# A change to a kernel

A Trainium2 kernel in Tile for eight cores. Each change is traced through the code before it is run; then its result is given, and at the end why.

## The inputs

From the reference program:

~~~python
kernel_name = 'mk_prb_d1_jaxref_r8_327a07'
_drawn_inputs = setup_float32
def setup_float32(seed: int=0):
    np.random.seed(seed)
    _w = jnp.asarray
    def _L0_attn_setup():
        import jax, jax.numpy as jnp
        import numpy as np
        D = 128
        K_LOW1 = D // 4
        K_LOW2 = D // 4
        def mix_precision_matmul(x, w):
            d = x.shape[-1]
            w1 = w[:K_LOW1]
            wh = w[K_LOW1:d - K_LOW2]
            w2 = w[d - K_LOW2:]
            y1 = jnp.matmul(x[..., :K_LOW1].astype(jnp.float16), w1.astype(jnp.float16)).astype(jnp.float32)
            yh = jnp.matmul(x[..., K_LOW1:d - K_LOW2], wh)
            y2 = jnp.matmul(x[..., d - K_LOW2:].astype(jnp.float16), w2.astype(jnp.float16)).astype(jnp.float32)
            return y1 + yh + y2
        key = jax.random.key(0)
        k1, k2, k3, k4 = jax.random.split(key, 4)
        B, N, d = (8, 256, D)
        x = jax.random.normal(k1, (B, N, d), dtype=jnp.float32)
        weight_qkv = jax.random.normal(k2, (d, 3 * d), dtype=jnp.float32) * d ** (-0.5)
        out_w = jax.random.normal(k3, (d, d), dtype=jnp.float32) * d ** (-0.5)
        out_b = jax.random.normal(k4, (d,), dtype=jnp.float32) * 0.01
        return {'x': x, 'weight_qkv': weight_qkv, 'out_w': out_w, 'out_b': out_b}
    _L0_attn_in = _L0_attn_setup()
    def _L0_ffn_setup():
        import jax, jax.numpy as jnp
        import numpy as np
        B, T = (2, 256)
        D_MODEL, D_HIDDEN = (128, 256)
        N_EXPERTS, TOP_K = (8, 2)
        N_TOKENS = B * T
        CAPACITY = 2 * N_TOKENS * TOP_K // N_EXPERTS
        key = jax.random.key(0)
        k_x, k_rw, k_w, k_v, k_o = jax.random.split(key, 5)
        x = jax.random.normal(k_x, (B, T, D_MODEL), jnp.float32)
        router_w = jax.random.normal(k_rw, (N_EXPERTS, D_MODEL), jnp.float32) * D_MODEL ** (-0.5)
        router_b = jnp.zeros((N_EXPERTS,), jnp.float32)
        W = jax.random.normal(k_w, (N_EXPERTS, D_MODEL, D_HIDDEN), jnp.float32) * D_MODEL ** (-0.5)
        V = jax.random.normal(k_v, (N_EXPERTS, D_MODEL, D_HIDDEN), jnp.float32) * D_MODEL ** (-0.5)
        W_out = jax.random.normal(k_o, (N_EXPERTS, D_HIDDEN, D_MODEL), jnp.float32) * D_HIDDEN ** (-0.5)
        return {'x': x, 'router_w': router_w, 'router_b': router_b, 'W': W, 'V': V, 'W_out': W_out}
    _L0_ffn_in = _L0_ffn_setup()
    _d = {'L0_attn_x': _L0_attn_in['x'], 'L0_attn_weight_qkv': _L0_attn_in['weight_qkv'], 'L0_attn_out_w': _L0_attn_in['out_w'], 'L0_attn_out_b': _L0_attn_in['out_b'], 'L0_ffn_router_w': _L0_ffn_in['router_w'], 'L0_ffn_router_b': _L0_ffn_in['router_b'], 'L0_ffn_W': _L0_ffn_in['W'], 'L0_ffn_V': _L0_ffn_in['V'], 'L0_ffn_W_out': _L0_ffn_in['W_out']}
    _x0 = _d['L0_attn_x']
    _d['L0_attn_x'] = jax.random.normal(jax.random.fold_in(jax.random.key(0), 1), (4, 1024, 128), dtype=_x0.dtype)
    del _x0
    return _d
def setup_float32(seed=0):
    import zlib
    import numpy as np
    out = dict(_drawn_inputs(seed))
    spreads = {'L0_ffn_router_b': (0.0, 0.1)}
    factors = {'L0_attn_out_b': 5.679}
    for name, (base, spread) in spreads.items():
        noise = np.random.default_rng([zlib.crc32(name.encode()), seed]).standard_normal(out[name].shape)
        drawn = base * np.exp(spread * noise) if base else spread * noise
        out[name] = jnp.asarray(drawn.astype(out[name].dtype))
    for name, factor in factors.items():
        out[name] = (out[name] * factor).astype(out[name].dtype)
    return out
def setup_inputs():
    return {k: jnp.asarray(v).astype(jnp.bfloat16) for k, v in setup_float32(0).items()}
~~~

## The kernel

This version passes the check below.

~~~python
from contextlib import ExitStack
from concourse import mybir
import concourse.bass as bass
A = mybir.AluOpType
AF = mybir.ActivationFunctionType
X = mybir.AxisListType.X
ET = mybir.EngineType
BF = mybir.dt.bfloat16
F32 = mybir.dt.float32
I32 = mybir.dt.int32
I16 = mybir.dt.int16
U16 = mybir.dt.uint16
ALL = [list(range(8))]
def input_shard_spec():
    e = ("core_a", "core_b", "hbm")
    return {
        "L0_attn_x": (("core_a", "core_b"), None, None),
        "L0_ffn_W": (e, None, None),
        "L0_ffn_V": (e, None, None),
        "L0_ffn_W_out": (e, None, None),
    }
def kernel(tc, ins, outs):
    nc = tc.nc
    xf = ins["L0_attn_x"].rearrange("b t d -> (b t) d")
    out = outs[0].rearrange("b t d -> (b t) d")
    xd = nc.dram_tensor("xn_rows", [4096, 144], I16)
    nc.scalar.preload_act_table_set("natural_log_exp_and_others")
    with tc.manual_schedule(engines={ET.PE, ET.Activation, ET.DVE, ET.Pool}), tc.sbuf_pool(name="sb", bufs=1) as sb, tc.psum_pool(name="ps", bufs=1) as ps, ExitStack() as stack:
        def S(shape, dtype=BF, name=None, **k):
            return sb.tile(shape, dtype, name=name, **k)
        def P(shape, dtype, name, tag, bufs):
            return ps.tile(shape, dtype, name=name, tag=tag, bufs=bufs)
        MTp = S([128, 192], name="MTp")
        MT = MTp[:, 32:64]
        MR = S([128, 8, 16], F32, name="MR")
        TL = S([128, 8, 2], F32, name="TL")
        YAs = [S([128, 8, 128], name=f"YA{h}") for h in range(2)]
        every = S([128, 8, 4, 128], name="every")
        nc.vector.memset(MTp[:], 0.0)
        cc = stack.enter_context(
            tc.collective(
                replica_groups=ALL,
                shared_outs=[MT, MR[:], TL[:], YAs[0][:], YAs[1][:], every[:], xd[:, :]],
                sems=13,
            )
        )
        sems = iter(list(cc.sems))
        def send(dst, src, acquire, **kw):
            recv = next(sems)
            inc = cc.remote_dma_broadcast_einops(dst, src, remote_sem=recv, **kw)
            cc.wait_inc(recv, inc, acquire=[acquire])
        x_sb = S([128, 8, 128], name="x_sb")
        xv = xf[:, :].rearrange("(j p) d -> p j d", p=128)
        nc.sync.dma_start(out=x_sb[:], in_=xv)
        rw_sb = S([128, 128], name="rw_sb")
        rb_bc = S([128, 8], name="rb_bc")
        wqkv = S([128, 384], name="wqkv")
        ow = S([128, 128], name="ow")
        w_e = S([128, 2, 256], name="w_e")
        wo_e = S([128, 2, 128], name="wo_e")
        nc.vector.memset(rw_sb[:], 0.0)
        nc.scalar.dma_start(out=rw_sb[0:8, :], in_=ins["L0_ffn_router_w"][:, :])
        nc.scalar.dma_start(out=rb_bc[:], in_=ins["L0_ffn_router_b"][:].partition_broadcast(128))
        nc.scalar.dma_start(out=wqkv[:], in_=ins["L0_attn_weight_qkv"][:, :])
        nc.scalar.dma_start(out=ow[:], in_=ins["L0_attn_out_w"][:, :])
        pid = nc.sync.partition_id()
        x_q = S([128, 4, 128], name="x_q")
        nc.sync.dma_start(out=w_e[:, 0, :], in_=ins["L0_ffn_W"][0, :, :])
        nc.sync.dma_start(out=w_e[:, 1, :], in_=ins["L0_ffn_V"][0, :, :])
        nc.sync.dma_start(out=wo_e[:], in_=ins["L0_ffn_W_out"][0, :, :].rearrange("(h p) d -> p h d", p=128))
        nc.sync.dma_start(out=x_q[:], in_=xf[bass.ds((pid % 2) * 512, 512), :].rearrange("(p i) d -> p i d", i=4))
        Wvo = S([128, 128], name="Wvo")
        nc.sync.dma_start(out=Wvo[127:128, :], in_=ins["L0_attn_out_b"][:].unsqueeze(0))
        def half(t, off, j):
            return t[:, bass.ds(off, 4), :][:, j, :]
        def xo(off, j):
            return half(x_sb, off, j)
        def xs(off, j):
            return half(x_sb, off, j)
        ident = S([128, 128], name="ident")
        U = S([128, 128], name="U")
        SL = S([128, 128], name="SL")
        ones = S([128, 128], name="ones")
        nc.vector.memset(ones[:], 1.0)
        eps = S([128, 1], F32, name="eps")
        nc.vector.memset(eps[:], 1e-5)
        xnT = S([128, 8, 128], name="xnT")
        nc.vector.memset(xnT[:].bitcast(I32), 0x3F803F80)
        NM = S([128, 4, 128], name="NM")
        nc.vector.memset(NM[:], 0.0)
        p_t = nc.tensor.partition_id()
        o_t = nc.tensor.snap((p_t % 2) * 4)
        p_v = nc.vector.partition_id()
        o_v = nc.vector.snap((p_v % 2) * 4)
        h_v = nc.vector.snap(4 - (p_v % 2) * 4)
        s_v = nc.vector.snap((p_v // 2) * 2 + (1 - p_v % 2))
        p_a = nc.scalar.partition_id()
        o_a = nc.scalar.snap((p_a % 2) * 4)
        nc.gpsimd.affine_select(
            out=ident[:], in_=ones[:], compare_op=A.is_equal, fill=0.0, base=0, pattern=[[-1, 128]], channel_multiplier=1
        )
        last = S([128, 128], name="last")
        nc.gpsimd.affine_select(
            out=last[:], in_=ones[:], compare_op=A.is_equal, fill=0.0, base=-127, pattern=[[0, 128]], channel_multiplier=1
        )
        Rm = S([128, 128], name="Rm")
        nc.vector.tensor_tensor(Rm[:], ident[:], last[:], A.subtract)
        it32 = S([128, 2, 2], I32, name="it32")
        itf = S([128, 1], F32, name="itf")
        nc.gpsimd.iota(it32[:, 0, :], pattern=[[0, 2]], base=0, channel_multiplier=1)
        p_g = nc.gpsimd.partition_id()
        o_g = nc.gpsimd.snap((p_g % 2) * 4)
        h_g = nc.gpsimd.snap(4 - (p_g % 2) * 4)
        s_g = nc.gpsimd.snap((p_g // 2) * 2 + (1 - p_g % 2))
        io8 = S([128, 2, 8, 4], U16, name="io8")
        nc.gpsimd.iota(io8[:], pattern=[[0, 2], [1, 8], [0, 4]], base=0, channel_multiplier=0)
        CS = S([128, 128], name="CS")
        nc.gpsimd.memset(CS[:, 0:1], 0.0)
        nc.gpsimd.memset(CS[:, 32:128], 4.0)
        nc.gpsimd.affine_select(
            out=U[:], in_=ones[:], compare_op=A.is_ge, fill=0.0, base=0, pattern=[[1, 128]], channel_multiplier=-1
        )
        nc.gpsimd.affine_select(
            out=SL[:], in_=ones[:], compare_op=A.is_gt, fill=0.0, base=0, pattern=[[-1, 128]], channel_multiplier=1
        )
        io256 = S([128, 256], BF, name="io256")
        nc.gpsimd.iota(io256[:], pattern=[[1, 256]], base=0, channel_multiplier=0, allow_small_or_imprecise_dtypes=True)
        iop = S([128, 2], F32, name="iop")
        nc.gpsimd.iota(iop[:], pattern=[[128, 2]], base=0, channel_multiplier=1, allow_small_or_imprecise_dtypes=True)
        shift = S([128, 8], F32, name="shift")
        nc.gpsimd.iota(shift[:], pattern=[[-512, 8]], base=-3328, channel_multiplier=0, allow_small_or_imprecise_dtypes=True)
        Dsb = S([128, 130], name="Dsb")
        nc.gpsimd.memset(Dsb[:, 129:130], 128.0)
        Vs = S([128, 8, 132], name="Vs")
        nc.gpsimd.memset(Vs[:, :, 128:129], 1.0)
        xg = S([128, 2, 144], I16, name="xg")
        nc.gpsimd.memset(xg[:], 0.0)
        ioq = S([128, 4, 128], BF, name="ioq")
        nc.gpsimd.iota(
            ioq[:], pattern=[[1, 4], [4, 128]], base=-256, channel_multiplier=0, allow_small_or_imprecise_dtypes=True
        )
        nc.vector.tensor_scalar(it32[:, 1, 0:1], it32[:, 0, 0:1], 3, None, A.bitwise_and)
        nc.vector.tensor_scalar(itf[:], it32[:, 1, 0:1], 0.0, None, A.is_equal)
        nc.vector.tensor_scalar(Dsb[:, 128:129], itf[:], -3968.0, 1024.0, A.mult, A.add)
        def warm(n, tag="s", bufs=2):
            w_ps = P([128, 4, 128], F32, f"warm{len(warms)}", tag, bufs)
            warms.append(w_ps)
            for _ in range(n):
                nc.tensor.matmul(
                    w_ps[:], lhsT=ones[:], rhs=ones[:].unsqueeze(1).to_broadcast([128, 4, 128]), start=True, stop=True
                )
        warms = []
        warm(4)
        MR0 = S([128, 8, 16], F32, name="MR0")
        nc.vector.memset(MR0[:], 0.0)
        regs = S([128, 4], F32, name="regs")
        nc.vector.tensor_copy(regs[:, 0:1], half(xnT, h_v, 0)[:, 0:1])
        nc.vector.tensor_copy(regs[:, 1:2], MR0[:, bass.ds(s_v, 1), :].rearrange("p a b -> p (a b)")[:, 0:1])
        st = S([128, 4, 6], F32, name="st")
        mr = S([128, 4, 4], F32, name="mr")
        lnv = S([128, 4], F32, name="lnv")
        nmean = S([128, 4], F32, name="nmean")
        for j in range(4):
            nc.vector.bn_stats(st[:, j, :], xo(o_v, j))
        for j in range(4):
            nc.vector.bn_aggr(mr[:, j, 0:2], st[:, j, :])
        xt_ps = P([128, 4, 128], BF, "xt_ps", "st", 2)
        for j in range(4):
            nc.tensor.transpose(xt_ps[:, j, :], xo(o_t, j), ident[:])
        xT = S([128, 4, 128], name="xT")
        nc.scalar.copy(xT[:], xt_ps[:])
        rwt_ps = P([128, 128], BF, "rwt_ps", "pv", 1)
        nc.tensor.transpose(rwt_ps[:], rw_sb[:], ident[:])
        warm(2)
        rwT = S([128, 8], name="rwT")
        nc.scalar.copy(rwT[:], rwt_ps[:, 0:8])
        nc.scalar.activation(lnv[:], mr[:, :, 1], AF.Ln, bias=eps[:, 0:1])
        nc.scalar.activation(mr[:, :, 2], lnv[:], AF.Exp, scale=-0.5)
        nc.scalar.preload_act_table_set("exp_and_others")
        nc.vector.tensor_scalar(nmean[:], mr[:, :, 0], -1.0, None, A.mult)
        nc.gpsimd.tensor_tensor(mr[:, :, 3], nmean[:], mr[:, :, 2], A.mult)
        send(MR[:], mr[:].rearrange("p j k -> p (j k)"), MR[:], repeat="R p f -> S p R f")
        sw_ps = P([128, 8], F32, "sw_ps", "s", 2)
        nc.tensor.matmul(sw_ps[:], lhsT=ones[:], rhs=rwT[:], start=True, stop=True)
        lg_ps = P([128, 4, 8], F32, "lg_ps", "m", 1)
        for j in range(4):
            nc.tensor.matmul(lg_ps[:, j, :], lhsT=xT[:, j, :], rhs=rwT[:], start=True, stop=True)
        t0 = S([128, 4, 8], F32, name="t0")
        dl = S([128, 4, 8], F32, name="dl")
        nc.vector.tensor_tensor(
            t0[:], sw_ps[:].unsqueeze(1).to_broadcast([128, 4, 8]), mr[:, :, 0].unsqueeze(2).to_broadcast([128, 4, 8]), A.mult
        )
        nc.vector.tensor_tensor(dl[:], lg_ps[:, 0:4, :], t0[:], A.subtract)
        xr = S([128, 4, 144], I16, name="xr")
        mx = S([128, 4, 8], F32, name="mx")
        mi = S([128, 4, 8], U16, name="mi")
        def lg(j):
            return xr[:, j, 128:144].bitcast(F32)
        def xn(j):
            return xr[:, j, 0:128].bitcast(BF)
        nc.vector.tensor_tensor(dl[:], dl[:], mr[:, :, 2].unsqueeze(2).to_broadcast([128, 4, 8]), A.mult)
        nc.vector.tensor_tensor(
            xr[:, :, 128:144].bitcast(F32), dl[:], rb_bc[:].unsqueeze(1).to_broadcast([128, 4, 8]), A.add
        )
        for j in range(4):
            nc.vector.max(mx[:, j, :], lg(j))
        for j in range(4):
            nc.vector.max_index(mi[:, j, :], mx[:, j, :], lg(j))
        eq = S([128, 2, 8, 4], name="eq")
        nc.vector.tensor_tensor(
            eq[:].rearrange("p k e j -> p e k j"),
            io8[:].rearrange("p k e j -> p e k j"),
            mi[:, :, 0:2].rearrange("p j k -> p k j").unsqueeze(1).to_broadcast([128, 8, 2, 4]),
            A.is_equal,
        )
        mask = S([128, 8, 4], name="mask")
        nc.vector.tensor_tensor(mask[:], eq[:, 0, :, :], eq[:, 1, :, :], A.add)
        xdv = xd[:, :].rearrange("(j r p) d -> j r p d", j=4, r=8)
        def send_row(j):
            dst = xdv[j].rearrange("r p d -> p r d")
            send(dst, xr[:, j, :], dst, repeat="R p f -> S p R f")
        xsn = S([128, 4, 128], name="xsn")
        def sibling(eng, j, off, core):
            m = MR[:, bass.ds(core, 1), :].rearrange("p a b -> p (a b)")[:, 4 * j + 2 : 4 * j + 4]
            eng.tensor_scalar(xsn[:, j, :], xs(off, j), m[:, 0:1], m[:, 1:2], A.mult, A.add)
        for j in (0, 3):
            nc.gpsimd.tensor_scalar(xn(j), xo(o_g, j), mr[:, j, 2:3], mr[:, j, 3:4], A.mult, A.add)
        send_row(0)
        sibling(nc.gpsimd, 2, h_g, s_g)
        send(MT, mask[:].rearrange("p e j -> p (e j)"), MT, rearrange="R p (S j) -> S p (R j)")
        wt_ps = P([128, 4, 128], F32, "wt_ps", "st", 2)
        for k in range(3):
            nc.tensor.matmul(wt_ps[:, k, :], lhsT=wqkv[:, 128 * k : 128 * k + 128], rhs=Rm[:], start=True, stop=True)
        nc.tensor.matmul(wt_ps[:, 3, :], lhsT=ow[:], rhs=ident[:], start=True, stop=True)
        warm(2)
        wT = S([128, 4, 128], name="wT")
        nc.scalar.copy(wT[:], wt_ps[:])
        for j in range(1, 3):
            nc.scalar.activation(xn(j), xo(o_a, j), AF.Identity, bias=mr[:, j, 3:4], scale=mr[:, j, 2:3])
        for j in range(1, 4):
            send_row(j)
        fold_ps = P([128, 2, 128], F32, "fold_ps", "pv", 1)
        nc.tensor.matmul(fold_ps[:, 0, :], lhsT=wT[:, 0, :], rhs=wT[:, 1, :], start=True, stop=True)
        nc.tensor.matmul(fold_ps[:, 1, :], lhsT=wT[:, 2, :], rhs=wT[:, 3, :], start=True, stop=True)
        warm(3)
        Aw = S([128, 128], name="Aw")
        nc.scalar.mul(Aw[:], fold_ps[:, 0, :], 128.0 ** -0.5)
        nc.scalar.copy(Wvo[0:127, :], fold_ps[0:127, 1, :])
        xno_ps = P([128, 4, 128], BF, "xno_ps", "st", 2)
        for j in range(4):
            nc.tensor.transpose(xno_ps[:, j, :], xn(j), ident[:])
        nc.scalar.copy(xnT[0:127, 0:4, :], xno_ps[0:127, :, :])
        qT = S([128, 4, 128], name="qT")
        for j in (0, 1, 3):
            sibling(nc.vector, j, h_v, s_v)
        xns_ps = P([128, 4, 128], BF, "xns_ps", "st", 2)
        for j in range(4):
            nc.tensor.transpose(xns_ps[:, j, :], xsn[:, j, :], ident[:])
        nc.vector.tensor_tensor_scan(CS[:, 1:32], ones[:, 0:31], MT[:, 0:31], 0.0, A.mult, A.add)
        ops = P([128, 1], F32, "ops", "pv", 1)
        rps = P([128, 128], F32, "rps", "m", 1)
        nc.tensor.matmul(ops[:], lhsT=CS[:], rhs=ones[:, 0:1], start=True, stop=True)
        nc.tensor.matmul(rps[:, 0:128], lhsT=MTp[:, 32:160], rhs=U[:], start=True, stop=False)
        nc.tensor.matmul(rps[:, 0:128], lhsT=MTp[:, 31:159], rhs=SL[:], start=False, stop=True)
        G = S([128, 256], name="G")
        nc.vector.tensor_scalar(G[:], io256[:], ops[:, 0:1], None, A.is_ge)
        nc.vector.tensor_copy(xnT[0:127, 4:8, :], xns_ps[0:127, :, :])
        nc.scalar.copy(Dsb[:, 0:128], rps[:, 0:128])
        tin = S([128, 2], F32, name="tin")
        rowi = S([128, 2], I32, name="rowi")
        junk = S([128, 2, 128], name="junk")
        tl = S([128, 8, 2], F32, name="tl")
        q_ps = P([128, 512], F32, "q_ps", "s", 2)
        nc.tensor.matmul(q_ps[:], lhsT=Aw[:], rhs=xnT[:, 0:4, :].rearrange("p j t -> p (j t)"), start=True, stop=True)
        qv = q_ps[:].rearrange("p (t i) -> p i t", i=4)
        nc.scalar.copy(qT[:, 0, :], qv[:, 0, :])
        nc.scalar.copy(qT[:, 1:4, :], qv[:, 1:4, :])
        def slots():
            cps = [P([128, 130], F32, f"cps{h}", ("pv", "m")[h], 1) for h in range(2)]
            for h in range(2):
                nc.tensor.matmul(cps[h][:], lhsT=G[:, 128 * h : 128 * h + 128], rhs=Dsb[:], start=True, stop=True)
            for h in range(2):
                nc.vector.tensor_scalar(
                    junk[:, h, :], cps[h][:, 0:128], iop[:, h : h + 1], 2944.0, A.is_le, A.add, accum_out=tin[:, h : h + 1]
                )
                nc.vector.tensor_tensor(rowi[:, h : h + 1], tin[:, h : h + 1], cps[h][:, 128:129], A.add)
                nc.gpsimd.indirect_dma_start(
                    out=xg[:, h, :],
                    out_offset=None,
                    in_=xd[:, :],
                    in_offset=bass.IndirectOffsetOnAxis(ap=rowi[:, h : h + 1], axis=0),
                    bounds_check=4095,
                    oob_is_err=False,
                )
            cpss.extend(cps)
        cpss = []
        tb = S([128, 2], F32, name="tb")
        def tcopy():
            for h in range(2):
                nc.scalar.copy(tb[:, h : h + 1], cpss[h][:, 129:130])
        def toks():
            for h in range(2):
                nc.vector.scalar_tensor_tensor(
                    tl[:, :, h], tb[:, h : h + 1].to_broadcast([128, 8]), tin[:, h : h + 1], shift[:], A.add, A.add
                )
            send(TL[:].rearrange("p r j -> p (r j)"), tl[:].rearrange("p e j -> p (e j)"), TL[:], rearrange="R p (S j) -> S p (R j)")
        Soh = S([128, 8, 2, 512], name="Soh")
        ioqf = ioq[:].rearrange("p i t -> p (i t)")
        def onehot(eng, e, h):
            eng.tensor_scalar(Soh[:, e, h, :], ioqf, TL[:, e, h : h + 1], None, A.is_equal)
        sqs = {}
        def square(e, h):
            sqs[e, h] = S([128, 512], name=f"sq{e}{h}")
            nc.scalar.activation(sqs[e, h][:], ioqf, AF.Square, scale=-1.0, bias=TL[:, e, h : h + 1])
        def onehot_act(e, h):
            nc.scalar.activation(Soh[:, e, h, :], sqs[e, h][:], AF.Relu, scale=-1.0, bias=1.0)
        def values(g):
            v_ps = P([128, 4, 128], F32, f"v_ps{g}", "st", 2)
            for j in range(4):
                nc.tensor.matmul(v_ps[:, j, :], lhsT=xnT[:, 4 * g + j, :], rhs=Wvo[:], start=True, stop=True)
            nc.scalar.copy(Vs[:, 4 * g : 4 * g + 4, 0:128], v_ps[:])
        att = S([128, 4, 128], F32, name="att")
        rinv = S([128, 4], F32, name="rinv")
        sps, qms, PTs, pvs = {}, {}, {}, {}
        mms = []
        def scores(i, now=True):
            s_ps = P([128, 1024], F32, f"s_ps{i}", "s", 2)
            for g in range(2):
                nc.tensor.matmul(
                    s_ps[:, 512 * g : 512 * g + 512],
                    lhsT=qT[:, i, :],
                    rhs=xnT[:, 4 * g : 4 * g + 4, :].rearrange("p j t -> p (j t)"),
                    start=True,
                    stop=True,
                )
            sps[i] = s_ps
            if now:
                rowmax(i)
        def rowmax(i):
            nc.vector.tensor_reduce(NM[:, i, 127:128], sps[i][:], axis=X, op=A.max, negate=True)
        def scores_only(i):
            scores(i, False)
        def qm(i):
            q = P([128, 128], F32, f"qm_ps{i}", "m", 1)[:] if i < 3 else mms[1][:, 128:256]
            nc.tensor.matmul(q, lhsT=ident[:], rhs=qT[:, i, :], start=True, stop=False)
            nc.tensor.matmul(q, lhsT=NM[:, i, :], rhs=ident[:], start=False, stop=True)
            qms[i] = S([128, 128], name=f"qm{i}")
            nc.scalar.copy(qms[i][:], q)
        sts = {}
        def pm(i, g):
            st_ps = sts[i, g] = P([128, 4, 128], F32, f"st_ps{i}{g}", "st", 2)
            for j in range(4):
                nc.tensor.matmul(st_ps[:, j, :], lhsT=xnT[:, 4 * g + j, :], rhs=qms[i][:], start=True, stop=True)
        def px(i, g):
            if g == 0:
                PTs[i] = S([128, 8, 128], name=f"PT{i}", tag="PT", bufs=4)
            nc.scalar.activation(PTs[i][:, 4 * g : 4 * g + 4, :], sts[i, g][:], AF.Exp)
        def pv(i):
            pvs[i] = P([128, 129], F32, f"pv_ps{i}", "m" if i % 2 else "pv", 1)
            for j in range(8):
                nc.tensor.matmul(pvs[i][:], lhsT=PTs[i][:, j, :], rhs=Vs[:, j, 0:129], start=(j == 0), stop=(j == 7))
        def recip(i):
            nc.vector.reciprocal(rinv[:, i : i + 1], pvs[i][:, 128:129])
        def attm(i):
            nc.scalar.mul(att[:, i, :], pvs[i][:, 0:128], rinv[:, i : i + 1])
        def attg(i):
            nc.gpsimd.tensor_scalar(att[:, i, :], pvs[i][:, 0:128], rinv[:, i : i + 1], None, A.mult)
        def xadd(i):
            nc.gpsimd.tensor_tensor(att[:, i, :], att[:, i, :], x_q[:, i, :], A.add)
        Ys = [S([128, 128], name=f"Y{h}") for h in range(2)]
        exs, xgTs, hTs, ths = {}, {}, {}, {}
        gmx = S([128, 2, 8], F32, name="gmx")
        gs = S([128, 4, 2], F32, name="gs")
        def ex_tr(h):
            if h == 0:
                exs[0] = P([128, 512], F32, "ex0", "pv", 1)
                exs[1] = P([128, 1024], F32, "ex1", "s", 2)
            xgt_ps = exs[1][:, 512 + 64 * h : 576 + 64 * h].bitcast(BF)
            nc.tensor.transpose(xgt_ps, xg[:, h, 0:128].bitcast(BF), ident[:])
            xgTs[h] = S([128, 128], name=f"xgT{h}")
            nc.scalar.copy(xgTs[h][:], xgt_ps)
        def ex_ab(h):
            for k in (1, 0):
                for c in range(2):
                    nc.tensor.matmul(
                        exs[h][:, 256 * k + 128 * c : 256 * k + 128 * c + 128],
                        lhsT=w_e[:, k, 128 * c : 128 * c + 128],
                        rhs=xgTs[h][:],
                        start=True,
                        stop=True,
                    )
        def gm(h):
            nc.vector.max(gmx[:, h, :], xg[:, h, 128:144].bitcast(F32))
        def gz():
            nc.vector.tensor_tensor(gs[:, 0, :], gmx[:, :, 0], gmx[:, :, 1], A.add)
            le = xg[:, :, 128:144].bitcast(F32)[:, :, bass.ds(p_v, 1)].rearrange("p h a -> p (h a)")
            nc.vector.scalar_tensor_tensor(gs[:, 1, :], gs[:, 0, :], -0.5, le, A.mult, A.add)
        def tz():
            nc.scalar.activation(gs[:, 2, :], gs[:, 1, :], AF.Tanh)
        def wz():
            nc.vector.tensor_scalar(gs[:, 3, :], gs[:, 2, :], 0.5, 0.5, A.mult, A.add)
        def ex_t(h):
            ths[h] = S([128, 256], F32, name=f"th{h}")
            nc.scalar.activation(ths[h][:], exs[h][:, 256:512], AF.Tanh, scale=0.5)
        def ex_h(h):
            gb = S([128, 256], F32, name=f"gb{h}")
            nc.vector.scalar_tensor_tensor(gb[:], ths[h][:], 1.0, exs[h][:, 256:512], A.add, A.mult)
            hTs[h] = S([128, 2, 128], name=f"hT{h}")
            nc.vector.scalar_tensor_tensor(
                hTs[h][:].rearrange("p c s -> p (c s)"), gb[:], 0.5, exs[h][:, 0:256], A.mult, A.mult
            )
        def ex_y(h):
            y_ps = exs[1][:, 640:768] if h else P([128, 128], F32, "y_ps", "m", 1)[:]
            for c in range(2):
                nc.tensor.matmul(y_ps, lhsT=hTs[h][:, c, :], rhs=wo_e[:, c, :], start=(c == 0), stop=(c == 1))
            nc.scalar.mul(Ys[h][:], y_ps, gs[:, 3, h : h + 1])
            send(YAs[h][:], Ys[h][:], YAs[h][:], repeat="R p f -> S p R f")
        mps = []
        def base_tiles():
            mm = [P([128, 1024], F32, f"m_ps{k}", "s", 2) for k in range(2)]
            mms.extend(mm)
            mps.extend(mm[1 - i % 2][:, 512 * (i // 2) : 512 * (i // 2) + 128] for i in range(4))
        def comb(i, h, es):
            for e in es:
                nc.tensor.matmul(
                    mps[i],
                    lhsT=Soh[:, e, h, 128 * i : 128 * i + 128],
                    rhs=YAs[h][:, e, :],
                    start=(h == 0 and e == es[0]),
                    stop=(h == 1 and e == es[-1]),
                )
        def comb0(i):
            comb(i, 0, (0, 1, 2, 4, 3, 5, 6, 7))
        def comb1(i):
            comb(i, 1, (1, 2, 3, 4, 5, 6, 7, 0))
        res = S([128, 4, 128], name="res")
        outr = out.rearrange("(r p i) d -> p r i d", r=8, i=4)
        def finish(i):
            nc.vector.tensor_tensor(res[:, i, :], mps[i], att[:, i, :], A.add)
            send(every[:, :, i, :], res[:, i, :], every[:, :, i, :], repeat="R p f -> S p R f")
            if i % 2:
                nc.sync.dma_start(out=outr[:, :, i - 1 : i + 1, :], in_=every[:, :, i - 1 : i + 1, :])
        slots()
        scores(0)
        tcopy()
        values(0)
        toks()
        scores(1)
        values(1)
        qm(0)
        scores(2)
        pm(0, 0)
        pm(0, 1)
        px(0, 0)
        qm(1)
        px(0, 1)
        ex_tr(0)
        pm(1, 0)
        ex_ab(0)
        px(1, 0)
        ex_t(0)
        gm(0)
        gm(1)
        onehot(nc.vector, 4, 0)
        gz()
        ex_h(0)
        pm(1, 1)
        ex_tr(1)
        px(1, 1)
        tz()
        qm(2)
        wz()
        scores_only(3)
        rowmax(3)
        base_tiles()
        onehot(nc.gpsimd, 0, 0)
        onehot(nc.gpsimd, 1, 0)
        onehot(nc.gpsimd, 2, 0)
        ex_ab(1)
        pm(2, 0)
        ex_y(0)
        pv(0)
        ex_t(1)
        px(2, 0)
        recip(0)
        pm(2, 1)
        attm(0)
        qm(3)
        pv(1)
        px(2, 1)
        ex_h(1)
        onehot(nc.gpsimd, 3, 0)
        pm(3, 0)
        ex_y(1)
        recip(1)
        px(3, 0)
        attm(1)
        onehot(nc.gpsimd, 0, 1)
        xadd(0)
        xadd(1)
        onehot(nc.vector, 5, 0)
        onehot(nc.vector, 6, 0)
        onehot(nc.vector, 7, 0)
        pm(3, 1)
        px(3, 1)
        pv(2)
        onehot(nc.vector, 1, 1)
        onehot(nc.vector, 2, 1)
        comb0(0)
        recip(2)
        attm(2)
        square(7, 1)
        comb0(2)
        comb0(1)
        onehot(nc.vector, 3, 1)
        onehot_act(7, 1)
        onehot(nc.vector, 4, 1)
        onehot(nc.vector, 5, 1)
        onehot(nc.vector, 6, 1)
        xadd(2)
        pv(3)
        recip(3)
        attm(3)
        xadd(3)
        comb1(0)
        finish(0)
        comb1(1)
        finish(1)
        comb1(2)
        finish(2)
        comb0(3)
        comb1(3)
        finish(3)
~~~

## The check

Each version is built for the chip and then run in the instruction-level simulator with its race detector on. The run must end, and the outputs must be finite and agree with the reference within bounds. A version can fail by a data race, a semaphore race, a deadlock, NaN or inf, wrong values, a read of memory that it has not written, or a refusal by the build. The simulator fills memory that was never written with NaN and refuses most reads of bytes that still belong to an earlier tile. Tile gives a tile its slot at its first write; tiles of one tag take their slots in the order in which the code first writes them, while other ready work may be reordered; a deadlock over slots is found when the kernel is built.

## Change 1, to the kernel above

~~~diff
--- before.py
+++ after.py
@@ -450,35 +450,34 @@
         qm(0)
         scores(2)
         pm(0, 0)
-        pm(0, 1)
         px(0, 0)
         qm(1)
+        ex_tr(0)
+        pm(0, 1)
+        ex_ab(0)
         px(0, 1)
-        ex_tr(0)
+        ex_t(0)
         pm(1, 0)
-        ex_ab(0)
         px(1, 0)
-        ex_t(0)
+        pm(1, 1)
+        ex_tr(1)
         gm(0)
         gm(1)
         onehot(nc.vector, 4, 0)
         gz()
         ex_h(0)
-        pm(1, 1)
-        ex_tr(1)
-        px(1, 1)
+        ex_y(0)
         tz()
         qm(2)
         wz()
-        scores_only(3)
-        rowmax(3)
+        px(1, 1)
+        scores(3)
         base_tiles()
         onehot(nc.gpsimd, 0, 0)
         onehot(nc.gpsimd, 1, 0)
         onehot(nc.gpsimd, 2, 0)
         ex_ab(1)
         pm(2, 0)
-        ex_y(0)
         pv(0)
         ex_t(1)
         px(2, 0)
@@ -486,9 +485,9 @@
         pm(2, 1)
         attm(0)
         qm(3)
+        ex_h(1)
         pv(1)
         px(2, 1)
-        ex_h(1)
         onehot(nc.gpsimd, 3, 0)
         pm(3, 0)
         ex_y(1)
~~~

### Trace

1. The hunks in order.
   - Hunk 1a: `ex_tr(0)` and `ex_ab(0)` move up around `pm(0, 1)`. This touches `exs[0]` (tag "pv", 1 slot), `exs[1]` (tag "s", 2 slots) and the "st" tag.
   - Hunk 1b: `ex_t(0)` follows `px(0, 1)`; `pm(1, 1)` and `ex_tr(1)` precede `gm`/`gz`; `px(1, 1)` goes after `wz()`.
   - Hunk 1c: `ex_y(0)` moves from after `pm(2, 0)` to directly after `ex_h(0)`. It touches `y_ps` (tag "m", 1 slot), `gs`, `Ys[0]` and one send.
   - Hunk 1d: `scores_only(3); rowmax(3)` becomes `scores(3)`.
   - Hunk 2: `ex_h(1)` moves ahead of `pv(1)` and `px(2, 1)`.

2. Does tag "s" still rotate? The first writes run s_ps0, s_ps1, s_ps2, ex1, s_ps3, then the `m_ps` pair. `ex1` is now written before `pm(0, 1)`. Its slot comes from s_ps1, whose reader `rowmax(1)` belongs to `scores(1)`, well earlier on VectorE. s_ps3 takes s_ps2's slot after `rowmax(2)`. `mms[1]`, first written in `qm(3)`, follows s_ps3, freed by `rowmax(3)`. `mms[0]` waits for `ex1`, last read in `ex_y(1)`, which precedes `comb0(1)`. No cycle arises.

3. Tag "st", two slots: the order is st00, st01, st10, st11, st20, st21. `pm(0, 1)` needs the `values(1)` tile, copied early. `pm(1, 0)` needs `px(0, 0)`, `pm(1, 1)` needs `px(0, 1)`, and both are emitted before. `pm(2, 0)` needs `px(1, 0)`; `pm(2, 1)` needs `px(1, 1)`, now after `wz()` but still ahead of `pm(2, 0)`. That order drains.

4. Tag "pv": `cps0` is followed by `ex0` at `ex_ab(0)`. Its readers are `junk`, `rowi` and `tcopy`, all emitted before. `pv(0)` then needs `ex_h(0)`, also emitted before. Tag "m": qm0, qm1, y_ps, qm2, pv1. `y_ps` needs ScalarE's copy in `qm(1)`, which is earlier; `qm(2)` needs the release of `y_ps`, by the multiply in `ex_y(0)`. Whether that multiply can run is the next point.

5. `ex_y(0)` ends its arithmetic with `nc.scalar.mul(Ys[h][:], y_ps, gs[:, 3, h : h + 1])`. With h=0 it reads `gs[:, 3, 0:1]`. Who writes that column? `gz()` writes `gs[:, 0, :]` and `gs[:, 1, :]`. `tz()` writes `gs[:, 2, :]`. Only `nc.vector.tensor_scalar(gs[:, 3, :], gs[:, 2, :], 0.5, 0.5, A.mult, A.add)` in `wz()` writes row 3. The new order is:
   `gz(); ex_h(0); ex_y(0); tz(); qm(2); wz()`.
   The read therefore precedes the write in the traced code. The old order placed `wz()` well before `ex_y(0)`.

6. Could the later write still be made to come first? Dependencies follow the order of tracing, so `wz()` is a write after this read and must wait for the multiply, not the reverse. On ScalarE, held to written order by `manual_schedule`, the multiply also precedes `tz()`'s Tanh. `wz()` reads `gs[:, 2, :]`, which that Tanh writes, so `wz()` cannot run before the multiply on any schedule. The multiply has no writer of row 3 to wait on; it does not hang, it runs.

7. Could the bytes have been filled otherwise? `gs = S([128, 4, 2], F32, name="gs")` is a tile of its own in a bufs=1 pool with no memset anywhere; rows 0 and 1 alone are written by then. It is not a loop buffer holding an earlier trip's weight. The bytes of row 3 are unwritten, and the simulator's fill there is NaN. If the read itself were let through, `Ys[0]` would become NaN on every partition, go out in the send into `YAs[0]`, and enter `comb0`.

8. Remaining places. The sends keep their sequence: TL, `ex_y(0)`, `ex_y(1)`, then `finish`, so the 13 semaphores pair as before. `ex_tr(1)` writes columns 576:640 of `exs[1]` and `ex_ab(1)` starts at column 0, after `xgTs[1]` is copied. `scores(3)` expands to the same two calls as before. Hunk 2 alters no engine's own order at `ex_h(1)`: it is VectorE work only, still between `recip(0)` and `recip(1)`, while `pv(1)` is TensorE and `px(2, 1)` ScalarE. It needs `ths[1]` and `exs[1]`, both ready from `ex_t(1)` and `ex_ab(1)`.

9. Weighing: the slot orders of steps 2 to 4 close. The one certain fault is `ex_y(0)` reading `gs[:, 3, 0:1]` before `wz()`, the only writer, met on every core and schedule. The forecast is a read of never-written memory; NaN in `Ys[0]` is its consequence and the second candidate for how it is reported.

Verdict before the run: it reads memory that it has not written, or goes out of bounds (chance of passing: 3 in 100).

### Result

The version read memory that it had not written, or went out of bounds.

~~~text
concourse.bass_interp.WorkerFailure: Worker process crashed during simulation: 1 (exit code 1), 2 (exit code 1), 3 (exit code 1), 4 (exit code 1), 5 (exit code 1), 6 (exit code 1), 8 (exit code 1)
Worker 1 raised RuntimeError: Attempt to read data for sbuf tensor gs_333 (id: 72) accessed memory that's uninitialized
(The other workers' errors are in this exception's `raised`, and on stderr.)
~~~

## Trying a fix

Step 5 found this fault: `gs_333` in worker 1's message is the tile `gs`, whose row 3 `ex_y(0)` reads before `wz()` writes it. Putting `tz()` and `wz()` first supplies that row while `ex_y(0)` stays ahead of `qm(2)`.

~~~diff
--- before.py
+++ after.py
@@ -467,8 +467,8 @@
         gz()
         ex_h(0)
+        tz()
+        wz()
         ex_y(0)
-        tz()
         qm(2)
-        wz()
         px(1, 1)
         scores(3)
~~~

`gz()`, `tz()` and `wz()` now write rows 0 to 3 of `gs` before the multiply reads row 3. Tag "m" keeps the change's order: qm1, y_ps, qm2, pv1, and no call that frees a slot moves behind its successor. The Pool queue meets the first YA send before its one-hots, which need only `TL`. The residual risk is an ordering or remote-semaphore fault that the early stop concealed, and it looks small. Chance of passing: 90 in 100.

The patched version passed the check.

The pass confirms that tracing `wz()` before `ex_y(0)` is enough in the simulator; the patched version was not run on a chip. It cures the fault with a dependency that the value needs, and keeps `ex_y(0)` ahead of `qm(2)`. Placing `ex_y(0)` behind `qm(2)` and `wz()` would also put the write before the read. In the forecast, "which need only `TL`" is false: `onehot` reads `ioqf` too. That the send sits in the Pool queue is not printed, so it is a guess.

## Why change 1 failed

The rule at work is that dependencies follow traced order, so a writer traced later cannot feed an earlier reader. Before the change, the call list itself protected the row: `wz()` stood well ahead of `ex_y(0)`.

A chip (not run) would multiply `y_ps` by whatever bytes lie in that row and send the product as `Ys[0]`, so the expert outputs of the first 128 slots would be wrong unless those bytes happened to hold the right weights.

The trace in hindsight. Steps 5 and 6 decided it and hold. Recounts agree: the sends are MR, four rows, MT, TL, two from `ex_y` and four from `finish`, 13 in all, and `ex_tr(1)` writes columns 576:640. The result settles step 9's doubt on reporting: the unwritten read itself was refused, so the NaN path of step 7 was not reached. The patched version keeps the first-write orders of steps 2 to 4 and passed, so no slot deadlock or second fault lay behind the read in the simulator.

To carry over. When calls in a hand-ordered kernel are moved, list the bytes that each moved call, or a call it moved past, reads and check that every write they need is still traced earlier; here `gs[:, 3, :]` is written by `wz()` alone.
